# A change to a kernel

A Trainium2 kernel in raw Bass for eight cores. Each change is traced through the code before it is run; then its result is given, and at the end why.

## The inputs

From the reference program:

~~~python
kernel_name = 'mk_dlrm_tower_d1_rec_r8_9a5cf5'
~~~

The reference program's inputs, by name, type and shape, before any split over the cores:

~~~text
dense_ctx: float32 [512, 16]
ids: int32 [512, 48]
tbl_0: float32 [125000, 32]
tbl_1: float32 [1250, 32]
tbl_2: float32 [1000, 32]
tbl_3: float32 [1000, 32]
tbl_4: float32 [125000, 32]
tbl_5: float32 [1250, 32]
tbl_6: float32 [1250, 32]
tbl_7: float32 [1250, 32]
tbl_8: float32 [1250, 32]
tbl_9: float32 [12500, 32]
tbl_10: float32 [1000, 32]
tbl_11: float32 [1250, 32]
tbl_12: float32 [1250, 32]
tbl_13: float32 [1250, 32]
tbl_14: float32 [1000, 32]
tbl_15: float32 [12500, 32]
tbl_16: float32 [12500, 32]
tbl_17: float32 [125000, 32]
tbl_18: float32 [1000, 32]
tbl_19: float32 [12500, 32]
tbl_20: float32 [125000, 32]
tbl_21: float32 [125000, 32]
tbl_22: float32 [12500, 32]
tbl_23: float32 [1250, 32]
tbl_24: float32 [1000, 32]
tbl_25: float32 [1000, 32]
tbl_26: float32 [1000, 32]
tbl_27: float32 [12500, 32]
tbl_28: float32 [1000, 32]
tbl_29: float32 [12500, 32]
tbl_30: float32 [1250, 32]
tbl_31: float32 [125000, 32]
tbl_32: float32 [1250, 32]
tbl_33: float32 [12500, 32]
tbl_34: float32 [1250, 32]
tbl_35: float32 [1000, 32]
tbl_36: float32 [1250, 32]
tbl_37: float32 [12500, 32]
tbl_38: float32 [1250, 32]
tbl_39: float32 [1250, 32]
tbl_40: float32 [1000, 32]
tbl_41: float32 [1000, 32]
tbl_42: float32 [12500, 32]
tbl_43: float32 [1000, 32]
tbl_44: float32 [12500, 32]
tbl_45: float32 [1000, 32]
tbl_46: float32 [1250, 32]
tbl_47: float32 [1000, 32]
W_top1: float32 [208, 512]
b_top1: float32 [512]
W_top2: float32 [512, 256]
b_top2: float32 [256]
W_top3: float32 [256, 1]
L0_rec_W0: float32 [2304, 128]
L0_rec_b0: float32 [128]
L0_rec_W1: float32 [3072, 128]
L0_rec_b1: float32 [128]
~~~

## The kernel

This version passes the check below. Parts that the changes do not touch are left out, as marked.

~~~python
from collections import namedtuple
from contextlib import ExitStack
import numpy as np
import concourse.bass as bass
from concourse import mybir
F32 = mybir.dt.float32
F32R = mybir.dt.float32r
F16 = mybir.dt.float16
I32 = mybir.dt.int32
ALU = mybir.AluOpType
ACT = mybir.ActivationFunctionType
AX_X = mybir.AxisListType.X
CORES = 8
NF, K = 48, 32
BATCH = 512 // CORES
C0, HID = 128, 64
N = 512
TB = N // K
TILES = BATCH // TB
NB = 6
NG = 16
NJ1 = HID // NG
NFB = NF // NB
HALF = N // 2
N1, N2, ND = 512, 256, 16
M1, M2 = N1 // 128, N2 // 128
N_BIAS = 2 + M1 + 2 * M2
O_ROW = 64
LANES0 = O_ROW + NF
X0_ROWS = [slice(0, NF), slice(O_ROW, LANES0)]
SPARE = [slice(NF, O_ROW), slice(LANES0, 128)]
GATHERS0 = TB // 2
QUARTER = HALF // 2
FPG = 128 // TB
GATHERS = NF // FPG
RIDING = len(range(0, 2 * GATHERS0, FPG))
IDS = GATHERS0 + (TILES - 1) * GATHERS - RIDING
XLO = 64
XROWS = XLO + NF
# ... lines 40 to 51 left out
     [0, 1, 2, 3, 4, 5, 12, 14, 17, 30, 31, 32, 33, 38, 40, 41]],
    [[10, 11, 12, 13, 14, 15, 16, 17, 28, 29, 34, 35, 40, 41, 46, 47],
     [4, 5, 24, 25, 26, 27, 30, 31, 32, 33, 36, 37, 38, 39, 42, 43]],
    [[6, 7, 8, 9, 10, 11, 22, 23, 24, 25, 26, 27, 28, 29, 46, 47],
     [0, 1, 2, 3, 4, 5, 36, 37, 38, 39, 40, 41, 42, 43, 44, 45]],
]
NI0 = (NB, 4)
CH0, CH1 = sum(NI0), NB * NJ1
SEL_A1, SEL_A0, SEL_B = 0, NJ1, NJ1 + 2
RAW_A0 = NJ1 * NG
RAW_B = RAW_A0 + 2 * 128
RAW = RAW_B + NB * NFB
W1_LOADS = [slice(0, 2), slice(2, NJ1)]
# ... lines 65 to 76 stand in the diff
        (1, 2, 0, None, 1, 4, 1), (1, 2, 1, None, 1, 4, 1), (1, 2, 2, None, 1, 4, 1), (1, 2, 3, None, 1, 4, 1),
        (1, 3, 0, None, 1, 4, 1), (1, 3, 1, None, 2, 2, 2), (1, 3, 2, None, 1, 4, 1), (1, 3, 3, None, 2, 3, 1),
    ]
    return [Step(q, *p) for q, p in enumerate(plan)]
# ... lines 81 to 88 stand in the diff
GATHER_AFTER = (2, 3, 3, 6, 8, 9, 10, 11, 12)
assert GATHERS_FIRST + len(GATHER_AFTER) == (TILES - 2) * GATHERS
SPLIT_LOTS = [[slice(lot.start, lot.stop - min(s.F for s in STEPS if (s.layer, s.j) == (layer, j)))
               for j, lot in enumerate(lots)] for layer, lots in enumerate(W_LOTS)]
def find(layer, tile, j, half=None):
    return next(s for s in STEPS if (s.layer, s.tile, s.j) == (layer, tile, j) and s.half in (None, half))
def before(kind, q):
    return sum({"D": s.D, "P": s.P, "F": s.F}[kind] for s in STEPS[:max(q, 0)])
def steps_with(kind, q):
    return sum({"D": s.D, "P": s.P}[kind] > 0 for s in STEPS[:max(q + 1, 0)])
def lots_of(count):
# ... lines 100 to 119 stand in the diff
SPLIT_K_IN = {t: find(0, t, 1).q + 3 for t in range(1, TILES)}
SPLIT_X_AFTER = {t: (find(1, 0, 0, 0) if t == 1 else STEPS[find(0, t, 0).q - 3]) for t in range(1, TILES)}
def pair_lanes():
    rows = np.full((2, CH0, 128), -1)
    done = set()
    for j in range(2):
        for i in range(NI0[j]):
            for big_f in range(len(COVER)):
                for lane, g in enumerate(COVER[big_f][j]):
                    f = NB * big_f + i
                    if (min(f, g), max(f, g)) in done:
                        continue
                    done.add((min(f, g), max(f, g)))
                    rows[0, NB * j + i, NFB * lane + big_f] = f * NF + g
                    if f != g:
                        rows[1, NB * j + i, NFB * lane + big_f] = g * NF + f
    assert len(done) == NF * (NF + 1) // 2
    return rows
def selections():
    a0 = np.zeros((128, 2, 128), np.float32)
    a1 = np.zeros((128, NJ1, NG), np.float32)
    b = np.zeros((128, NB, NFB), np.float32)
    for lane in range(128):
        big_g, big_f = divmod(lane, NFB)
        for j in range(2):
            g = COVER[big_f][j][big_g]
            a0[[g, XLO + g], j, lane] = 1
    for big_g in range(NG):
        for j in range(NJ1):
            a1[[NJ1 * big_g + j, HID + NJ1 * big_g + j], j, big_g] = 1
    for big_f in range(NFB):
        for i in range(NB):
            b[[NB * big_f + i, O_ROW + NB * big_f + i], i, big_f] = 1
    return np.concatenate([part.reshape(128, -1) for part in (a1, a0, b)], axis=1).astype(np.float16)
def tower_kernel(nc, tables, ids, select, w0_pairs, bias_w1, dense_t, wt1, wt2, y):
# ... lines 155 to 162 stand in the diff
        rows = sb("rows", [128, IDS], I32)
        x0 = sb("x0", [128, HALF], F32)
        gathered = sb("gathered", [128, TILES - 1, GATHERS * K], F32)
        x_raw = sb("x_raw", [NF, 2, N], F32)
        x_dram = [nc.dram_tensor(f"x_{t}", (GATHERS, FPG, TB, K), F32, kind="Internal").ap() for t in range(TILES)]
        x_stack = sb("x_stack", [128, 2, N], F32R)
        k_stack = sb("k_stack", [128, 2, N], F32R)
        sel = sb("sel", [128, SEL_B, 128], F32R)
        B = sb("B", [128, B_SLOTS, NB, N], F32)
        at = (nc.sbuf_base + 31) // 32 * 32
        c_p = sb("c_p", [128, DEPTH, P_MOST * N], F32)
        lo_p = nc.alloc_sbuf_tensor_at("lo_p", [128, DEPTH, P_MOST * N], F32R, offset=at)
        c_f = sb("c_f", [128, DEPTH, F_MOST * N], F32)
        hi_p = sb("hi_p", [128, DEPTH, P_MOST * N], F32R)
        hi_d = sb("hi_d", [128, DEPTH, D_MOST * N], F32R)
        lo_d = sb("lo_d", [128, DEPTH, D_MOST * N], F32R)
# ... lines 179 to 181 left out
        w_full = [sb("w0_full", [128, CH0, C0], F32),
                  bias_and_w1[:, N_BIAS:].rearrange("p (c n) -> p c n", n=C0)]
        w_hi = [sb("w0_hi", [128, CH0, C0], F32R), sb("w1_hi", [128, CH1, C0], F32R)]
        w_lo = [sb("w0_lo", [128, CH0, C0], F32R), sb("w1_lo", [128, CH1, C0], F32R)]
        r1 = sb("r1", [128, N], F32)
        s0 = sb("s0", [128, BATCH], F32)
        s1 = sb("s1", [128, BATCH], F32)
        wt1_sb = w_full[0][:].rearrange("p c n -> p (c n)")[:, 0:2 * N1].rearrange("p (c n) -> p c n", c=2)
        wt2_sb = sb("wt2_sb", [128, M1, N2], F32)
        h1 = sb("h1", [128, M1, BATCH], F32)
        h2 = sb("h2", [128, M2, BATCH], F32)
        y_sb = sb("y_sb", [1, BATCH], F32)
# ... lines 194 to 209 stand in the diff
            if s.layer and s.tile == TILES - 1:
                return [(z[:, 0:HALF], slice(half * HALF, (half + 1) * HALF)) for half, z in enumerate((z0[1], z0[0]))]
            if s.layer:
                return [(z1[:, c:c + n], slice(0, n))]
# ... lines 214 to 220 stand in the diff
        w1_in = [sem(f"w1_in_{lot}") for lot in range(len(W1_LOADS))]
        mlp_in = sem("mlp_in")
# ... lines 223 to 231 stand in the diff
        x_hi = sem("x_hi")
        x_lo = sem("x_lo")
        x_raw_out = [sem(f"x_raw_out_{t}") for t in range(TILES)]
# ... lines 235 to 241 stand in the diff
        w_hi_ready = [sem("w0_hi_ready"), sem("w1_hi_ready")]
        w_lo_ready = [sem("w0_lo_ready"), sem("w1_lo_ready")]
        A_ready = sem("A_ready")
        prod_d = sem("prod_d")
        prod_p = sem("prod_p")
        prod_f = sem("prod_f")
        hi_d_ready = sem("hi_d_ready")
        hi_p_ready = sem("hi_p_ready")
        lo_d_ready = sem("lo_d_ready")
        lo_p_ready = sem("lo_p_ready")
        used_f = sem("used_f")
        used_d = sem("used_d")
        used_p = sem("used_p")
# ... lines 255 to 263 left out
        h2_psum = sem("h2_psum")
        h2_ready = [sem("h2_ready_act"), sem("h2_ready_dve")]
        y_psum = sem("y_psum")
        y_ready = sem("y_ready")
        y_out = sem("y_out")
        block = ctx.enter_context(nc.Block())
        def relus_before(tile, half=None):
            return (half or 0) if tile == 0 else tile + 1
        def wait_summed(eng, s):
            assert s.P or s.D
            if s.P:
                eng.wait_ge(used_p, steps_with("P", s.q))
# ... lines 276 to 289 stand in the diff
            sp.dma_start(sel_raw, select).then_inc(sel_in, 16)
            sp.dma_start(pairs_raw, w0_pairs.rearrange("p (h s l) -> p h s l", h=2, s=CH0)).then_inc(w0_in, 16)
            def load_w1(n):
                lot = W1_LOADS[n]
                here = slice(N_BIAS + lot.start * NB * C0 if n else 0, N_BIAS + lot.stop * NB * C0)
                sp.dma_start(bias_and_w1[:, here], bias_w1[:, here]).then_inc(w1_in[n], 16)
            sp.wait_ge(x0_in[0], 16 * (GATHERS0 // 2))
            load_w1(0)
            def send_x(t):
                first = RIDING if t == 1 else 0
                if t == 1:
                    sp.wait_ge(x0_in[1], 16 * (GATHERS0 // 2))
                    for e, lanes in enumerate(SPARE):
                        sp.dma_start(x_dram[t][0:RIDING].rearrange("j f b k -> (j f) b k")
                                     .rearrange("(g e) b k -> e b g k", e=2)[e],
                                     x0[lanes, :].rearrange("p (g k) -> p g k", k=K)).then_inc(x_raw_out[t], 16)
                sp.wait_ge(gather_done[t], 16 * (GATHERS - first))
                sp.dma_start(x_dram[t][first:].rearrange("j f b k -> (f b) j k"),
                             gathered[:, t - 1, first * K:].rearrange("p (j k) -> p j k", k=K)
# ... lines 309 to 314 left out
            def load_B(t, p):
                lo, hi = B_PARTS[p]
                if t >= B_SLOTS:
                    sp.wait_ge(prod_f, before("F", find(1, t - B_SLOTS, NJ1 - 1).q + 1))
                sp.dma_start(B[:, t % B_SLOTS, lo:hi, :], x_dram[t].rearrange("j f b k -> (j f) (b k)")
                             .rearrange("(o F i) n -> o F i n", i=NB, o=1)[:, :, lo:hi, :]
                             .to_broadcast([NG, NFB, hi - lo, N])).then_inc(B_in[t][p], 16)
            def place(t):
# ... lines 323 to 325 left out
                load_B(t, 1)
            place(1)
            load_w1(1)
            sp.wait_ge(zeroed, 2)
            sp.dma_start(s0[0:ND, :], dense_t).then_inc(dense_in, 16)
            sp.dma_start(wt2_sb[:], wt2.rearrange("(c p) n -> p c n", p=128)).then_inc(mlp_in, 16)
            for t in range(2, TILES):
                place(t)
            sp.wait_ge(used_f, find(0, TILES - 1, 1).q + 1)
            sp.dma_start(wt1_sb, wt1.rearrange("(c p) n -> p c n", p=128)).then_inc(mlp_in, 16)
            sp.wait_ge(y_ready, 1)
            sp.dma_start(y, y_sb[:]).then_inc(y_out, 16)
# ... lines 338 to 347 stand in the diff
            for g in range(GATHERS0):
                pool.indirect_dma_start(x0[:, g * K:(g + 1) * K], None, tables,
                                        bass.IndirectOffsetOnAxis(rows[:, g:g + 1], 0)
                                        ).then_inc(x0_in[g // (GATHERS0 // 2)], 16)
            def gather(t, j):
                at = GATHERS0 + (t - 1) * GATHERS + j - RIDING
                pool.indirect_dma_start(gathered[:, t - 1, j * K:(j + 1) * K], None, tables,
                                        bass.IndirectOffsetOnAxis(rows[:, at:at + 1], 0)
                                        ).then_inc(gather_done[t], 16)
            def lo_parts(s):
                for lot in lots_of(s.P):
                    pool.wait_ge(hi_p_ready, before("P", s.q) + lot.stop)
                    pool.tensor_tensor(part(lo_p, s, s.P)[:, lot, :], part(c_p, s, s.P)[:, lot, :],
                                       part(hi_p, s, s.P)[:, lot, :].bitcast(F32),
                                       ALU.subtract).then_inc(lo_p_ready, lot.stop - lot.start)
            def split_x(t):
                pool.wait_ge(lo_p_ready, before("P", SPLIT_X_AFTER[t].q + 1))
                pool.wait_ge(x_hi, t)
                pool.tensor_tensor(x_stack[XLO:XROWS, t % 2, :], x_raw[:, t % 2, :],
                                   x_stack[0:NF, t % 2, :].bitcast(F32), ALU.subtract).then_inc(x_lo, 1)
# ... lines 368 to 371 left out
            for _ in range(GATHERS_FIRST):
                gather(*later.pop(0))
            for s in STEPS:
                if s.P:
# ... lines 376 to 379 left out
                for _ in range(GATHER_AFTER.count(s.q)):
                    gather(*later.pop(0))
        @block.scalar
        def _(act):
            act.wait_ge(sel_in, 16)
            act.activation(sel[:, SEL_A1:SEL_A0, :].rearrange("p j (g f) -> p (j g) f", f=NFB),
                           sel_raw[:, 0:RAW_A0].rearrange("p (c o) -> p c o", o=1)
                           .to_broadcast([128, RAW_A0, NFB]), ACT.Copy).then_inc(sel_ready, 1)
            act.activation(sel[:, SEL_A0:SEL_B, :], sel_raw[:, RAW_A0:RAW_B].rearrange("p (s l) -> p s l", s=2),
                           ACT.Copy).then_inc(sel_ready, 1)
            def hi_weights(layer, j):
                lot = SPLIT_LOTS[layer][j]
                if layer:
                    act.wait_ge(w1_in[j // 2], 16)
                else:
# ... lines 395 to 412 stand in the diff
                if t >= 3:
                    act.wait_ge(A_ready, find(0, t - 2, 1).q + 1)
                act.activation(x_stack[0:NF, t % 2, :], x_raw[:, t % 2, :], ACT.Copy).then_inc(x_hi, 1)
            def hi_parts_d(s):
                n = cols(s)[1]
                if s.D:
                    wait_d_free(act, s)
                for d in range(s.D):
                    g = before("D", s.q) + d
# ... lines 422 to 429 stand in the diff
                    act.wait_ge(prod_p, before("P", s.q) + made.stop)
                    act.activation(part(hi_p, s, s.P)[:, lot, :], part(c_p, s, s.P)[:, lot, :],
                                   ACT.Copy).then_inc(hi_p_ready, lot.stop - lot.start)
            def relu_0(t, half=None):
                last = find(0, t, len(NI0) - 1, half)
                c, n = cols(last)
                wait_summed(act, last)
                if t >= 2:
                    act.wait_ge(A_ready, find(1, t - 2, NJ1 - 1).q + 1)
                z = sums_of(last)[0][0]
                act.activation(k_stack[0:HID, t % 2, c:c + n], z[0:HID], ACT.Relu,
                               bias=biases[0:HID, 0:1]).then_inc(k_hi, 1)
                act.wait_ge(k_hi, relus_before(t, half) + 1)
                act.activation(z, z, ACT.Relu, bias=biases[:, 0:1]).then_inc(relu0, 1)
            def relu_1(t, half=None):
                if half == 0:
                    act.wait_ge(half_summed, 1)
                else:
                    wait_summed(act, find(1, t, NJ1 - 1))
                if t:
                    act.wait_ge(sum1, t)
                sums, at = sums_of(find(1, t, NJ1 - 1))[half or 0]
                act.activation(r1[:, at], sums, ACT.Relu, bias=biases[:, 1:2]).then_inc(relu1, 1)
# ... lines 453 to 462 stand in the diff
                if s == find(0, 0, 0, 1):
                    relu_0(0, 0)
                if s == find(1, 0, 0, 1):
                    hi_weights(1, 2)
                if s == find(1, 0, 1, 1):
                    hi_weights(1, 3)
                if s == find(1, 0, 0, 0):
                    relu_0(0, 1)
                for t in range(TILES - 1):
                    if s.q == RELU_1_AFTER[t]:
                        relu_1(t)
            for s in STEPS:
                hi_parts_d(s)
                if s.P:
# ... lines 477 to 487 left out
            for m in range(0, M1, 2):
                act.wait_ge(h1_psum, m + 1)
                act.activation(h1[:, m, :], h1_banks[m][:, 0:BATCH], ACT.Relu,
                               bias=biases[:, 2 + m:3 + m]).then_inc(h1_ready[0], 1)
            act.wait_ge(h2_psum, 1)
            act.activation(h2[:, 0, :], h2_banks[0][:, 0:BATCH], ACT.Relu,
                           bias=biases[:, 2 + M1:3 + M1]).then_inc(h2_ready[0], 1)
            act.wait_ge(y_psum, 1)
            act.activation(y_sb[:], y_bank[0:1, 0:BATCH], ACT.Copy).then_inc(y_ready, 1)
        @block.vector
        def _(dve):
            dve.memset(x_stack[32:64].bitcast(F32), 0.0).then_inc(zeroed, 1)
            dve.memset(s0[0:HID, :], 0.0).then_inc(zeroed, 1)
            def sum_w0(j):
                lot = W_LOTS[0][j]
                dve.wait_ge(w0_in, 16)
                dve.tensor_tensor(w_full[0][:, lot, :], pairs_raw[:, 0, lot, :], pairs_raw[:, 1, lot, :],
                                  ALU.add).then_inc(w0_summed, 1)
            def lo_weights(layer, j):
                lot = SPLIT_LOTS[layer][j]
                if not layer:
                    dve.wait_ge(w0_summed, j + 1)
# ... lines 510 to 524 stand in the diff
                        dve.wait_ge(B_in[s.tile][p], 16)
# ... lines 526 to 554 stand in the diff
                if s == STEPS[0]:
# ... lines 556 to 563 stand in the diff
                    wait_d_free(dve, s)
                for d in range(s.D):
                    g = before("D", s.q) + d
                    dve.wait_ge(hi_d_ready, g + 1)
                    dve.tensor_tensor(part(lo_d, s, s.D)[:, d, :], c_d[g % 2][:, 0:n],
                                      part(hi_d, s, s.D)[:, d, :].bitcast(F32), ALU.subtract).then_inc(lo_d_ready, 1)
            def split_k(t, half=None):
                last = find(0, t, len(NI0) - 1, half)
                c, n = cols(last)
                dve.wait_ge(relu0, relus_before(t, half) + 1)
                dve.tensor_tensor(k_stack[HID:, t % 2, c:c + n], sums_of(last)[0][0][0:HID],
                                  k_stack[0:HID, t % 2, c:c + n].bitcast(F32),
                                  ALU.subtract).then_inc(k_lo, 1)
            def sum_0(t, half=None):
                last = find(0, t, len(NI0) - 1, half)
                c, n = cols(last)
                dve.wait_ge(relu0, relus_before(t, half) + 1)
                dve.tensor_reduce(s0[HID:, t * TB + c // K:t * TB + (c + n) // K],
                                  sums_of(last)[0][0][HID:].rearrange("p (b k) -> p b k", k=K),
                                  AX_X, ALU.add).then_inc(sum0, 1)
            def sum_1(t, half=None):
                first, n = (0, N) if half is None else (half * HALF, HALF)
                dve.wait_ge(relu1, t + (half or 0) + 1)
                dve.tensor_reduce(s1[:, t * TB + first // K:t * TB + (first + n) // K],
                                  r1[:, first:first + n].rearrange("p (b k) -> p b k", k=K),
                                  AX_X, ALU.add).then_inc(sum1, 1)
            dve.wait_ge(sel_in, 16)
            dve.tensor_copy(sel_b0.rearrange("p s (g f) -> p s g f", f=NFB),
                            sel_raw[:, RAW_B:].rearrange("p (s o f) -> p s o f", s=NB, o=1)
                            .to_broadcast([128, NB, NG, NFB])).then_inc(sel_b0_ready, 1)
# ... lines 594 to 597 left out
            def after(s):
                if s == find(0, 0, 1, 1):
                    split_k(0, 0)
                    sum_0(0, 0)
                if s == find(1, 0, 1, 0):
                    split_k(0, 1)
                if s == find(1, 0, 0, 1):
                    sum_0(0, 1)
                for t in range(TILES - 1):
                    if s.q == RELU_1_AFTER[t] + 1:
                        sum_1(t)
                if s.layer and s.j == 0 and 0 < s.tile < TILES - 1:
                    sum_0(s.tile)
                if s.q == SPLIT_K_IN[TILES - 1]:
# ... lines 612 to 619 stand in the diff
                    lo_weights(1, 1)
                if s == find(1, 0, 1, 1):
                    lo_weights(1, 2)
                if s == find(0, 1, 0):
                    lo_weights(1, 3)
                lo_parts_d(s)
                after(s)
            sum_1(TILES - 1, 0)
            sum_1(TILES - 1, 1)
            dve.wait_ge(mlp_in, 16 * 2)
            for m in range(1, M1, 2):
                dve.wait_ge(h1_psum, m + 1)
                dve.tensor_scalar(h1[:, m, :], h1_banks[m][:, 0:BATCH], biases[:, 2 + m:3 + m], 0.0,
                                  ALU.add, ALU.max).then_inc(h1_ready[1], 1)
            dve.wait_ge(h2_psum, 2)
            dve.tensor_scalar(h2[:, 1, :], h2_banks[1][:, 0:BATCH], biases[:, 3 + M1:4 + M1], 0.0,
# ... lines 636 to 691 stand in the diff
                rounds = [[sums] for sums in sums_of(s)] if s == STEPS[-1] else [sums_of(s)]
                def add(sums, weight, products, start=False, stop=False):
                    for z, at in sums:
                        last = pe.matmul(z, weight, products[:, at], start=start, stop=stop)
# ... lines 696 to 709 stand in the diff
                            (0, s.P, hi_p, lo_p, lo_p_ready, before("P", s.q), used_p)):
                        for i in range(count):
                            pe.wait_ge(ready, n_before + i + 1)
                            w = NB * s.j + first + i
                            ends = i == count - 1
                            add(sums, hi_of[:, w, :], part(hi, s, count)[:, i, :])
                            add(sums, hi_of[:, w, :], part(lo, s, count)[:, i, :])
                            last = add(sums, lo_of[:, w, :], part(hi, s, count)[:, i, :],
                                       stop=closes(s) and ends and (first == 0 or not s.P))
                            if ends and used_up:
                                last.then_inc(used, 1)
                            between()
                    if not used_up:
                        last.then_inc(half_summed, 1)
            def h1_of_s0(m):
                pe.matmul(h1_banks[m][:, 0:BATCH], wt1_sb[:, 0, m * 128:(m + 1) * 128], s0[:], start=True, stop=False)
            def start_mlp():
                pe.wait_ge(sum0, relus_before(TILES))
                pe.wait_ge(zeroed, 2)
                pe.wait_ge(dense_in, 16)
                pe.wait_ge(mlp_in, 16 * 2)
                pe.wait_ge(relu0, relus_before(TILES))
                pe.wait_ge(relu1, TILES - 1)
# ... lines 733 to 760 stand in the diff
                        pe.wait_ge(k_lo, relus_before(TILES))
# ... lines 762 to 774 stand in the diff
                chunks(s, between)
            start_mlp()
            pe.wait_ge(relu1, TILES)
            h1_of_s0(M1 - 1)
            pe.wait_ge(sum1, TILES + 1)
            for m in range(M1):
                pe.matmul(h1_banks[m][:, 0:BATCH], wt1_sb[:, 1, m * 128:(m + 1) * 128], s1[:], start=False,
                          stop=True).then_inc(h1_psum, 1)
            pe.wait_ge(lo_d_ready, before("D", len(STEPS)))
            pe.wait_ge(prod_f, before("F", len(STEPS)))
            for c in range(M1):
                pe.wait_ge(h1_ready[c % 2], c // 2 + 1)
                for m in range(M2):
                    last = pe.matmul(h2_banks[m][:, 0:BATCH], wt2_sb[:, c, m * 128:(m + 1) * 128], h1[:, c, :],
                                     start=c == 0, stop=c == M1 - 1)
                    if c == M1 - 1:
                        last.then_inc(h2_psum, 1)
            for m in range(M2):
                pe.wait_ge(h2_ready[m], 1)
                last = pe.matmul(y_bank[0:1, 0:BATCH], wt3_sb[:, m:m + 1], h2[:, m, :], start=m == 0, stop=m == M2 - 1)
            last.then_inc(y_psum, 1)
def kernel(**inputs):
    import concourse.bacc as _bacc
    from concourse.bass_utils import run_bass_kernel_spmd as _run
    tables = [np.asarray(inputs[f"tbl_{f}"]) for f in range(NF)]
    sizes = [t.shape[0] for t in tables]
    starts = np.concatenate([[0], np.cumsum(sizes)[:-1]]).astype(np.int32)
    def by_lane(a):
        quarters = a[:TB].reshape(2, 2, GATHERS0 // 2, NF).transpose(1, 3, 0, 2).reshape(2, NF, GATHERS0)
        riding = a[TB:2 * TB, :RIDING * FPG].reshape(TB, GATHERS0, 2).transpose(2, 0, 1)
        first = np.concatenate([quarters[0], riding[0], quarters[1], riding[1]])
        rest = a[TB:].reshape(TILES - 1, TB, GATHERS, FPG).transpose(3, 1, 0, 2).reshape(128, -1)
        return np.concatenate([first, rest[:, RIDING:]], axis=1)
# ... lines 808 to 810 left out
    w1 = np.asarray(inputs["L0_rec_W1"]).reshape(NFB, NB, NG, NJ1, C0)
    wt1 = np.asarray(inputs["W_top1"])
    nz = HID + C0
    arrays = {
        "tables": np.concatenate(tables),
        "select": selections(),
# ... lines 817 to 828 left out
    bases = by_lane(np.broadcast_to(starts, (BATCH, NF)))
    per_core = []
    for core in range(CORES):
        own = slice(core * BATCH, (core + 1) * BATCH)
# ... lines 833 to 836 left out
    for name, a in {**arrays, **per_core[0]}.items():
        args[name] = nc.dram_tensor(name, a.shape, mybir.dt.from_np(a.dtype), kind="ExternalInput").ap()
# ... lines 839 to 842 left out
~~~

## The check

Each version is built for the chip and then run in the instruction-level simulator with its race detector on. The run must end, and the outputs must be finite and agree with the reference within bounds. A version can fail by a data race, a semaphore race, a deadlock, NaN or inf, wrong values, a read of memory that it has not written, or a refusal by the build. The simulator fills memory that was never written with NaN and refuses most reads of bytes that still belong to an earlier tile. The race detector takes semaphore waits and drains, with what follows from them, as order. Queue order serves between TensorE's matmuls and transposes, except in the row-tile case below; on another engine it does not order a compute instruction's write after an earlier compute instruction's read, whatever the distance. It also counts as data races, when nothing orders them, two engines on one PSUM bank and 32-partition quadrant, reads included; two matmuls from different row tiles of one tiling mode into one bank and quadrant; and two Pool instructions in which different Q7 cores both read or both write the same 16 partitions, the cores being counted from each operand's start partition. A wait on an engine's compute instruction covers its earlier compute instructions. Most reads of SBUF or PSUM bytes last written under another tensor's name are refused, padding included.

## Change 1, to the kernel above

~~~diff
--- before.py
+++ after.py
@@ -65,12 +65,13 @@
 W_LOTS = [[slice(0, NB), slice(NB, CH0)], [slice(NB * j, NB * (j + 1)) for j in range(NJ1)]]
 B_PARTS = [(0, 3), (3, NB)]
 WARM_UP = 14
-B0_PAIRS = (1, 2, 0)
+WARM_UP_BETWEEN = 8
+B0_LOTS = (slice(4, NB), slice(0, 4))
 Step = namedtuple("Step", "q layer tile j half D P F")
 def make_steps():
     plan = [
-        (0, 0, 0, 0, 2, 0, 4), (0, 0, 1, 0, 0, 2, 2), (0, 0, 0, 1, 2, 2, 2), (0, 0, 1, 1, 1, 1, 2),
-        (1, 0, 0, 0, 2, 2, 2), (1, 0, 1, 0, 1, 2, 3), (1, 0, 0, 1, 1, 1, 4), (1, 0, 1, 1, 0, 2, 4),
+        (0, 0, 0, 0, 1, 2, 3), (0, 0, 1, 0, 0, 2, 2), (0, 0, 0, 1, 1, 2, 3), (0, 0, 1, 1, 1, 1, 2),
+        (1, 0, 0, 0, 1, 2, 3), (1, 0, 1, 0, 1, 2, 3), (1, 0, 0, 1, 1, 2, 3), (1, 0, 1, 1, 1, 2, 3),
         (0, 1, 0, None, 1, 3, 2), (0, 1, 1, None, 1, 1, 2), (1, 0, 2, None, 1, 3, 2), (1, 0, 3, None, 2, 2, 2),
         (0, 2, 0, None, 1, 3, 2), (0, 2, 1, None, 1, 2, 1), (1, 1, 0, None, 1, 4, 1), (1, 1, 1, None, 2, 2, 2),
         (1, 1, 2, None, 2, 3, 1), (1, 1, 3, None, 0, 4, 2), (0, 3, 0, None, 2, 3, 1), (0, 3, 1, None, 0, 3, 1),
@@ -81,8 +82,7 @@
 STEPS = make_steps()
 for _s in STEPS:
     assert _s.F >= 1 and _s.D + _s.P + _s.F == (NB if _s.layer else NI0[_s.j])
-assert not STEPS[0].P
-D_MOST, P_MOST, F_MOST = 2, 4, 2
+D_MOST, P_MOST, F_MOST = 2, 4, 3
 DEPTH = 3
 B_SLOTS = 3
 GATHERS_FIRST = 3
@@ -100,20 +100,23 @@
     return [slice(i, min(i + 2, count)) for i in range(0, count, 2)]
 def product_lots(s):
     return lots_of(s.P) if s.P == P_MOST else [slice(0, s.P)]
+def f_lots(s):
+    return [slice(s.F - 2, s.F), slice(0, s.F - 2)] if s == STEPS[0] else [slice(0, s.F)]
 def cols(s):
     return (0, N) if s.half is None else (s.half * HALF, HALF)
+def frees(q):
+    return q - (DEPTH if STEPS[q].half is None else 2 * DEPTH)
 def closes(s):
     return s.j == (NJ1 - 1 if s.layer else len(NI0) - 1)
 A_DEPTH = 3
-MAKE = {s.q: (s.q - A_DEPTH, 0) for s in STEPS}
-MAKE[find(0, 0, 1, 1).q] = (0, 2)
-MAKE[find(1, 0, 0, 0).q] = (find(0, 0, 0, 1).q, 5)
+MAKE = {s.q: (s.q - A_DEPTH, 0) for s in STEPS[find(1, 0, 0, 0).q:]}
+MAKE[find(1, 0, 0, 0).q] = (find(0, 0, 1, 1).q, 2)
 MAKE[find(1, 0, 0, 1).q] = (find(1, 0, 0, 0).q, 5)
 MAKE[find(0, 1, 0).q] = (find(1, 0, 0, 1).q, 2)
 for _t in range(1, TILES):
     for _s in (find(0, _t, 0), find(1, _t, 0)):
         MAKE[_s.q] = max(MAKE[_s.q], (_s.q - A_DEPTH, 4))
-for _s in STEPS[A_DEPTH + 1:]:
+for _s in STEPS[find(1, 0, 1, 0).q:]:
     MAKE[_s.q] = max(MAKE[_s.q], MAKE[_s.q - 1])
 RELU_0_AFTER = {t: find(0, t, 1).q + 2 for t in range(1, TILES)}
 RELU_1_AFTER = [find(1, t, NJ1 - 1).q + 2 for t in range(TILES - 1)]
@@ -155,8 +158,8 @@
     with ExitStack() as ctx:
         def sb(name, shape, dt):
             return ctx.enter_context(nc.sbuf_tensor(name, shape, dt))
-        def bank(name):
-            return ctx.enter_context(nc.psum_tensor(name, [128, N], F32))
+        def bank_pair(name):
+            return ctx.enter_context(nc.psum_tensor(name, [128, 2 * N], F32))
         def sem(name):
             return ctx.enter_context(nc.semaphore(name))
         ids_and_bases = sb("ids_and_bases", [128, 2, IDS], I32)
@@ -194,16 +197,21 @@
         flat_p = c_p[:].rearrange("p a n -> p (a n)")
         sel_raw = flat_p[:, 0:RAW // 2].bitcast(F16)
         pairs_raw = flat_p[:, RAW // 2:RAW // 2 + 2 * CH0 * C0].rearrange("p (h s l) -> p h s l", h=2, s=CH0)
-        x0_parts = hi_p[:, 0, 0:2 * HALF].rearrange("p (h n) -> p h n", h=2)
-        sel_b0 = hi_p[:, 0, 2 * HALF:2 * HALF + NB * 128].rearrange("p (s l) -> p s l", s=NB)
-        z0 = [bank("z0_even"), bank("z0_odd")]
-        z1 = bank("z1")
-        A = [bank(f"A_{i}") for i in range(A_DEPTH)]
-        c_d = [bank("c_d_even"), bank("c_d_odd")]
-        b_banks = [A[2], z0[1], z1]
+        sel_b0 = hi_d[:, DEPTH - 1, 0:NB * 128].rearrange("p (s l) -> p s l", s=NB)
+        a_01 = bank_pair("A_0_1")
+        a_z = bank_pair("A_2_z1")
+        z_c_even = bank_pair("z0_c_d_even")
+        z_c_odd = bank_pair("z0_c_d_odd")
+        A = [a_01[:, 0:N], a_01[:, N:], a_z[:, 0:N]]
+        z1 = a_z[:, N:]
+        z0 = [pair[:, 0:N] for pair in (z_c_even, z_c_odd)]
+        c_d = [pair[:, N:] for pair in (z_c_even, z_c_odd)]
+        first_banks = [[a_01, z_c_even], [a_z, z_c_odd]]
+        def A_of(q):
+            return A[(q - A_DEPTH - 1) % A_DEPTH]
         last = STEPS[-1].q
-        h1_banks = [A[(last - 1) % A_DEPTH], A[(last - 2) % A_DEPTH], z1, z0[1]]
-        h2_banks = [A[last % A_DEPTH], c_d[0]]
+        h1_banks = [A_of(last - 1), A_of(last - 2), z1, z0[1]]
+        h2_banks = [A_of(last), c_d[0]]
         y_bank = c_d[1]
         def sums_of(s):
             c, n = cols(s)
@@ -214,7 +222,10 @@
             return [(z0[s.half if s.tile == 0 else (s.tile + 1) % 2][:, c:c + n], slice(0, n))]
         def part(buffer, s, count, depth=DEPTH):
             n = cols(s)[1]
-            return buffer[:, s.q % depth, 0:count * n].rearrange("p (c n) -> p c n", n=n)
+            at = 0 if s.half is None else s.q // depth % 2 * (buffer.shape[2] // 2)
+            return buffer[:, s.q % depth, at:at + count * n].rearrange("p (c n) -> p c n", n=n)
+        def spread(ap):
+            return ap.rearrange("p c (e n) -> p c e n", e=2)
         ids_in = sem("ids_in")
         sel_in = sem("sel_in")
         w0_in = sem("w0_in")
@@ -223,9 +234,6 @@
         dense_in = sem("dense_in")
         rows_ready = sem("rows_ready")
         x0_in = [sem(f"x0_in_{half}") for half in range(2)]
-        x0_hi = sem("x0_hi")
-        x0_lo = sem("x0_lo")
-        first_rows = sem("first_rows")
         b0_psum = sem("b0_psum")
         b0_ready = sem("b0_ready")
         gather_done = [sem(f"gather_done_{t}") for t in range(TILES)]
@@ -235,7 +243,6 @@
         x_in = [sem(f"x_in_{t}") for t in range(TILES)]
         B_in = [[sem(f"B_in_{t}_{p}") for p in range(len(B_PARTS))] for t in range(TILES)]
         zeroed = sem("zeroed")
-        x0_zeroed = sem("x0_zeroed")
         sel_b0_ready = sem("sel_b0_ready")
         sel_ready = sem("sel_ready")
         w0_summed = sem("w0_summed")
@@ -276,14 +283,14 @@
             else:
                 eng.wait_ge(used_d, steps_with("D", s.q))
         def wait_f_free(eng, s):
-            if s.q >= DEPTH:
-                eng.wait_ge(used_f, s.q - DEPTH + 1)
+            if frees(s.q) >= 0:
+                eng.wait_ge(used_f, frees(s.q) + 1)
         def wait_d_free(eng, s):
-            if steps_with("D", s.q - DEPTH):
-                eng.wait_ge(used_d, steps_with("D", s.q - DEPTH))
+            if steps_with("D", frees(s.q)):
+                eng.wait_ge(used_d, steps_with("D", frees(s.q)))
         def wait_p_free(eng, s):
-            if steps_with("P", s.q - DEPTH):
-                eng.wait_ge(used_p, steps_with("P", s.q - DEPTH))
+            if steps_with("P", frees(s.q)):
+                eng.wait_ge(used_p, steps_with("P", frees(s.q)))
         @block.sync
         def _(sp):
             sp.dma_start(ids_and_bases[:], ids.rearrange("p (h i) -> p h i", h=2)).then_inc(ids_in, 16)
@@ -338,10 +345,6 @@
             sp.wait_ge(y_out, 16)
         @block.gpsimd
         def _(pool):
-            pool.memset(x0_parts[0:O_ROW, :, :].bitcast(F32), 0.0).then_inc(x0_zeroed, 1)
-            pool.wait_ge(x0_zeroed, 1)
-            pool.memset(x0_parts[O_ROW:, :, 0:QUARTER].bitcast(F32), 0.0).then_inc(x0_zeroed, 1)
-            pool.wait_ge(x0_zeroed, 2)
             pool.wait_ge(ids_in, 16)
             pool.tensor_tensor(rows[:], ids_and_bases[:, 0, :], ids_and_bases[:, 1, :], ALU.add).then_inc(rows_ready, 1)
             pool.wait_ge(rows_ready, 1)
@@ -395,18 +398,13 @@
                     act.wait_ge(w0_summed, j + 1)
                 act.activation(w_hi[layer][:, lot, :], w_full[layer][:, lot, :],
                                ACT.Copy).then_inc(w_hi_ready[layer], 1)
-            def x0_hi_part():
-                act.wait_ge(x0_zeroed, 1)
-                act.wait_ge(x0_in[1], 16 * (GATHERS0 // 2))
-                for e, rows_of in enumerate(X0_ROWS):
-                    act.activation(x0_parts[rows_of, 0, e * QUARTER:(e + 1) * QUARTER], x0[rows_of, QUARTER:HALF],
-                                   ACT.Copy).then_inc(x0_hi, 1)
             def copy_b0(half):
-                for place, pair in enumerate(B0_PAIRS):
-                    n = half * (NB // 2) + place
-                    act.wait_ge(b0_psum, n + 1)
-                    act.activation(B[:, 0, 2 * pair:2 * pair + 2, half * HALF:(half + 1) * HALF],
-                                   b_banks[n % 3][:].rearrange("p (i n) -> p i n", i=2), ACT.Copy).then_inc(b0_ready, 1)
+                for place, lot in enumerate(B0_LOTS):
+                    count = lot.stop - lot.start
+                    act.wait_ge(b0_psum, 2 * half + place + 1)
+                    act.activation(B[:, 0, lot, half * HALF:(half + 1) * HALF].rearrange("p i (e n) -> p e i n", e=2),
+                                   first_banks[half][place][:].rearrange("p (e i n) -> p e i n", e=2, n=QUARTER)
+                                   [:, :, 0:count, :], ACT.Copy).then_inc(b0_ready, 1)
             def split_x(t):
                 act.wait_ge(x_in[t], 16)
                 act.wait_ge(zeroed, 1)
@@ -422,8 +420,6 @@
                     act.wait_ge(prod_d, g + 1)
                     act.activation(part(hi_d, s, s.D)[:, d, :], c_d[g % 2][:, 0:n], ACT.Copy).then_inc(hi_d_ready, 1)
             def hi_parts_p(s):
-                if s.q == DEPTH:
-                    act.wait_ge(A_ready, find(0, 0, 1, 1).q + 1)
                 wait_p_free(act, s)
                 for lot in lots_of(s.P):
                     made = next(made for made in product_lots(s) if made.stop >= lot.stop)
@@ -453,10 +449,9 @@
             hi_weights(0, 0)
             hi_weights(0, 1)
             copy_b0(0)
-            x0_hi_part()
+            copy_b0(1)
             def after(s):
                 if s == find(0, 0, 0, 0):
-                    copy_b0(1)
                     hi_weights(1, 0)
                 if s == find(0, 0, 1, 0):
                     hi_weights(1, 1)
@@ -510,15 +505,9 @@
                 dve.wait_ge(w_hi_ready[layer], j + 1)
                 dve.tensor_tensor(w_lo[layer][:, lot, :], w_full[layer][:, lot, :], w_hi[layer][:, lot, :].bitcast(F32),
                                   ALU.subtract).then_inc(w_lo_ready[layer], 1)
-            def x0_lo_part():
-                for e, rows_of in enumerate(X0_ROWS):
-                    dve.wait_ge(x0_hi, e + 1)
-                    here = slice(e * QUARTER, (e + 1) * QUARTER)
-                    dve.tensor_tensor(x0_parts[rows_of, 1, here], x0[rows_of, QUARTER:HALF],
-                                      x0_parts[rows_of, 0, here].bitcast(F32), ALU.subtract).then_inc(x0_lo, 1)
             def wait_B(s, upto):
                 if s.tile == 0:
-                    dve.wait_ge(b0_ready, NB if s.layer else ((s.half or 0) + 1) * (NB // 2))
+                    dve.wait_ge(b0_ready, 4 if s.layer else 2 * (s.half or 0) + 2)
                     return
                 for p, (lo, hi) in enumerate(B_PARTS):
                     if upto > lo:
@@ -526,29 +515,38 @@
             def products(s):
                 c, n = cols(s)
                 dve.wait_ge(A_ready, s.q + 1)
-                a = A[s.q % A_DEPTH][:, 0:n]
-                wide = a.rearrange("p (o n) -> p o n", o=1)
+                if s.q <= A_DEPTH:
+                    a = first_banks[s.half][0][:].rearrange("p (o e n) -> p o e n", o=1, e=2)
+                    a = a[:, :, :, (2 + s.j) * QUARTER:(3 + s.j) * QUARTER]
+                else:
+                    a = A_of(s.q)[:, 0:n].rearrange("p (o e n) -> p o e n", o=1, e=2)
+                def product(out, chunks_of_B):
+                    count = chunks_of_B.stop - chunks_of_B.start
+                    return dve.tensor_tensor(spread(out), spread(B[:, s.tile % B_SLOTS, chunks_of_B, c:c + n]),
+                                             a.to_broadcast([128, count, 2, n // 2]), ALU.mult)
+                def products_f():
+                    first = s.D + s.P
+                    for place, lot in enumerate(f_lots(s)):
+                        if s == STEPS[0]:
+                            dve.wait_ge(b0_ready, place + 1)
+                        product(part(c_f, s, s.F)[:, lot, :], slice(first + lot.start, first + lot.stop)
+                                ).then_inc(prod_f, lot.stop - lot.start)
                 if s == STEPS[0]:
-                    for place, lot in enumerate(lots_of(s.F)):
-                        dve.wait_ge(b0_ready, place + 1)
-                        dve.tensor_tensor(part(c_f, s, s.F)[:, lot, :],
-                                          B[:, 0, s.D + lot.start:s.D + lot.stop, c:c + n],
-                                          wide.to_broadcast([128, lot.stop - lot.start, n]),
-                                          ALU.mult).then_inc(prod_f, lot.stop - lot.start)
+                    products_f()
                 for d in range(s.D):
                     g = before("D", s.q) + d
                     wait_B(s, s.P + d + 1)
                     if g >= 2:
                         dve.wait_ge(lo_d_ready, g - 1)
-                    dve.tensor_tensor(c_d[g % 2][:, 0:n], B[:, s.tile % B_SLOTS, s.P + d, c:c + n], a,
-                                      ALU.mult).then_inc(prod_d, 1)
+                    if g == 1:
+                        dve.wait_ge(b0_ready, 4)
+                    product(c_d[g % 2][:, 0:n].rearrange("p (o n) -> p o n", o=1), slice(s.P + d, s.P + d + 1)
+                            ).then_inc(prod_d, 1)
                 if s.P:
                     wait_B(s, s.P)
                     wait_p_free(dve, s)
                     for lot in product_lots(s):
-                        count = lot.stop - lot.start
-                        dve.tensor_tensor(part(c_p, s, s.P)[:, lot, :], B[:, s.tile % B_SLOTS, lot, c:c + n],
-                                          wide.to_broadcast([128, count, n]), ALU.mult).then_inc(prod_p, count)
+                        product(part(c_p, s, s.P)[:, lot, :], lot).then_inc(prod_p, lot.stop - lot.start)
                 for t in SPLIT_K_IN:
                     if s.q == SPLIT_K_IN[t]:
                         split_k(t)
@@ -556,8 +554,7 @@
                     return
                 wait_B(s, s.D + s.P + s.F)
                 wait_f_free(dve, s)
-                dve.tensor_tensor(part(c_f, s, s.F), B[:, s.tile % B_SLOTS, s.D + s.P:s.D + s.P + s.F, c:c + n],
-                                  wide.to_broadcast([128, s.F, n]), ALU.mult).then_inc(prod_f, s.F)
+                products_f()
             def lo_parts_d(s):
                 n = cols(s)[1]
                 if s.D:
@@ -612,8 +609,6 @@
                     sum_0(TILES - 1)
             for s in STEPS:
                 products(s)
-                if s == STEPS[0]:
-                    x0_lo_part()
                 if s == STEPS[1]:
                     lo_weights(1, 0)
                 if s == STEPS[2]:
@@ -636,56 +631,31 @@
                               ALU.add, ALU.max).then_inc(h2_ready[1], 1)
         @block.tensor
         def _(pe):
-            def from_x0(out, which):
-                matrix = sel[0:LANES0, which, :] if which < SEL_B else sel_b0[0:LANES0, which - SEL_B, :]
-                for h in range(2):
-                    last = pe.matmul(out, matrix, x0_parts[0:LANES0, h, :], start=h == 0, stop=h == 1)
-                return last
-            def select_first(chosen):
-                for e, row in enumerate((0, O_ROW)):
-                    here = slice(row, row + NF)
-                    for out, which, signal in chosen:
-                        matrix = sel[here, which, :] if which < SEL_B else sel_b0[here, which - SEL_B, :]
-                        last = pe.matmul(out[:, e * QUARTER:(e + 1) * QUARTER], matrix.bitcast(F32),
-                                         x0[here, 0:QUARTER], start=True, stop=True)
-                        if e and signal:
-                            last.then_inc(signal, 1)
-                    if not e:
-                        last.then_inc(first_rows, 1)
-                        rows_done[0] += 1
-                        pe.wait_ge(first_rows, rows_done[0])
-            rows_done = [0]
-            def first_pair(place):
-                out = b_banks[place]
-                return [(out[:, i * HALF:(i + 1) * HALF], SEL_B + 2 * B0_PAIRS[place] + i, b0_psum if i else None)
-                        for i in range(2)]
-            def first_A(s):
-                return (A[s.q][:, 0:HALF], SEL_A0 + s.j, A_ready)
+            def select(half):
+                pe.wait_ge(x0_in[half], 16 * (GATHERS0 // 2))
+                for n in (4, 5, 6, 7, 0, 1, 2, 3):
+                    for e, row in enumerate((0, O_ROW)):
+                        here = slice(row, row + NF)
+                        matrix = sel_b0[here, n, :] if n < NB else sel[here, SEL_A0 + n - NB, :]
+                        at = e * N + n % 4 * QUARTER
+                        last = pe.matmul(first_banks[half][n < 4][:, at:at + QUARTER], matrix.bitcast(F32),
+                                         x0[here, half * QUARTER:(half + 1) * QUARTER], start=True, stop=True)
+                    if n in (NB - 1, 3):
+                        last.then_inc(b0_psum, 1)
+                    elif n >= NB:
+                        last.then_inc(A_ready, 1)
             def make_A(s):
-                if s.q >= A_DEPTH:
-                    pe.wait_ge(prod_f, before("F", s.q - A_DEPTH + 1))
-                if s.q == A_DEPTH:
-                    pe.wait_ge(prod_d, STEPS[0].D)
-                out = A[s.q % A_DEPTH]
+                pe.wait_ge(prod_f, before("F", s.q - A_DEPTH + 1))
+                out = A_of(s.q)
                 c, n = cols(s)
                 if s.layer:
                     pe.wait_ge(k_lo, relus_before(s.tile, s.half if s.tile == 0 and s.half is not None else 1) + 1)
                     pe.matmul(out[:, 0:n], sel[:, SEL_A1 + s.j, :], k_stack[:, s.tile % 2, c:c + n],
                               start=True, stop=True).then_inc(A_ready, 1)
-                elif s.tile == 0:
-                    pe.wait_ge(x0_lo, 2)
-                    from_x0(out[:, 0:n], SEL_A0 + s.j).then_inc(A_ready, 1)
                 else:
                     pe.wait_ge(x_lo, s.tile)
                     pe.matmul(out[:], sel[0:XROWS, SEL_A0 + s.j, :], x_stack[0:XROWS, s.tile % 2, :],
                               start=True, stop=True).then_inc(A_ready, 1)
-            def make_b0():
-                pe.wait_ge(x0_lo, 2)
-                for place, pair in enumerate(B0_PAIRS):
-                    pe.wait_ge(b0_ready, place + 1)
-                    for i in range(2):
-                        last = from_x0(b_banks[place][:, i * HALF:(i + 1) * HALF], SEL_B + 2 * pair + i)
-                    last.then_inc(b0_psum, 1)
             def chunks(s, between):
                 w_of, hi_of, lo_of = w_full[s.layer], w_hi[s.layer], w_lo[s.layer]
                 opens = s.j == 0 and not (s.layer and s.half == 1)
@@ -696,14 +666,16 @@
                     return last
                 for sums in rounds:
                     used_up = sums is rounds[-1]
-                    for f in range(s.F):
-                        made = lots_of(s.F)[f // 2].stop if s == STEPS[0] else s.F
+                    made = 0
+                    for lot in f_lots(s):
+                        made += lot.stop - lot.start
                         pe.wait_ge(prod_f, before("F", s.q) + made)
-                        last = add(sums, w_of[:, NB * s.j + s.D + s.P + f, :], part(c_f, s, s.F)[:, f, :],
-                                   start=opens and f == 0)
-                        if used_up and f == s.F - 1:
-                            last.then_inc(used_f, 1)
-                        between()
+                        for f in range(lot.start, lot.stop):
+                            last = add(sums, w_of[:, NB * s.j + s.D + s.P + f, :], part(c_f, s, s.F)[:, f, :],
+                                       start=opens and f == f_lots(s)[0].start)
+                            if used_up and made == s.F and f == lot.stop - 1:
+                                last.then_inc(used_f, 1)
+                            between()
                     pe.wait_ge(w_lo_ready[s.layer], s.j + 1)
                     for first, count, hi, lo, ready, n_before, used in (
                             (s.P, s.D, hi_d, lo_d, lo_d_ready, before("D", s.q), used_d),
@@ -733,28 +705,28 @@
                 pe.wait_ge(prod_f, before("F", len(STEPS) - 1))
                 for m in range(M1 - 1):
                     h1_of_s0(m)
+            def warm_up(bank, count):
+                for _ in range(count):
+                    pe.matmul(bank, sel[:, 0, :], sel[:, 0:N // 128, :].rearrange("p s l -> p (s l)"),
+                              start=True, stop=True)
             pe.wait_ge(sel_ready, 1)
-            for _ in range(WARM_UP):
-                pe.matmul(A[0][:], sel[:, 0, :], sel[:, 0:N // 128, :].rearrange("p s l -> p (s l)"),
-                          start=True, stop=True)
+            warm_up(A[0], WARM_UP)
             pe.wait_ge(sel_ready, 2)
             pe.wait_ge(sel_b0_ready, 1)
-            pe.wait_ge(x0_zeroed, 2)
-            pe.wait_ge(x0_in[0], 16 * (GATHERS0 // 2))
-            select_first([first_A(STEPS[0])] + first_pair(0))
-            select_first(first_pair(1))
-            select_first(first_pair(2) + [first_A(STEPS[1])])
+            select(0)
+            warm_up(A[2], WARM_UP_BETWEEN)
+            select(1)
             for s in STEPS:
                 if s.layer == 0 and s.j == 0:
                     if s.tile:
                         held = 1 if s.tile == 1 else relus_before(s.tile - 1)
                         pe.wait_ge(k_lo, held)
                         pe.wait_ge(sum0, held)
-                    elif s.half:
-                        pe.wait_ge(b0_ready, NB)
+                    else:
+                        pe.wait_ge(b0_ready, 2 * s.half + 2)
                 if s.layer and s.j == 0 and s.half != 1:
                     if s.tile == 0:
-                        pe.wait_ge(b0_ready, NB)
+                        pe.wait_ge(b0_ready, 4)
                     elif s.tile < TILES - 1:
                         pe.wait_ge(relu1, s.tile)
                     else:
@@ -762,13 +734,8 @@
                         pe.wait_ge(sum0, relus_before(TILES))
                 done = [0]
                 def between():
-                    if (s.q, done[0]) == (0, 1):
-                        make_b0()
-                    if (s.q, done[0]) == (0, 2):
-                        pe.wait_ge(b0_ready, NB // 2 + 1)
-                        make_A(STEPS[2])
                     for target in STEPS:
-                        if target.q >= A_DEPTH and MAKE[target.q] == (s.q, done[0]):
+                        if target.q > A_DEPTH and MAKE[target.q] == (s.q, done[0]):
                             make_A(target)
                     done[0] += 1
                 between()
~~~

### Trace

1. Diff, in order.
- Constants: WARM_UP_BETWEEN, B0_LOTS = (4:6, 0:4); the first eight plan rows; F_MOST 2 to 3; the no-P assert for step 0 goes.
- f_lots, frees and MAKE: order of F products, slot reuse, make_A only for q > 3.
- PSUM: eight single banks become four pairs a_01, a_z, z_c_even, z_c_odd. sel_b0 moves from hi_p to hi_d slot 2; x0_parts goes.
- part() gains a half-slot offset; spread() is added.
- Semaphores x0_hi, x0_lo, first_rows and x0_zeroed go, with Pool's memsets.
- ACT: copy_b0 reads pairs; both halves precede the steps; x0_hi_part goes.
- DVE: products read a from first_banks for q <= 3; x0_lo_part goes.
- PE: select(half) replaces select_first, from_x0 and make_b0; second warm-up; b0_ready thresholds become 2 and 4.

2. PSUM space. A pair is 2 x 512 fp32 = 4 KiB, two banks; four pairs make eight banks. No growth.

3. SBUF space. c_f grows from 3*2*512*4 = 12288 to 18432 bytes. The printed tensors, with TILES 4 and IDS 24: index, x0, gathered, x_raw, stacks and sel 18976; B 36864; c_p 24576 (lo_p lies on it); c_f 18432; hi_p 24576; hi_d and lo_d 24576; biases with w1 10+3072 floats, 12328; w0_full 5120; the splits 34816; r1, s0, s1, wt2, h1, h2, y 8448. The sum is 208712, against about 208 KiB = 212992 in the Trainium skill's SBUF page. Lines 179 to 181 are hidden; about 4,100 bytes remain. No overflow shows.

4. part() bounds. c_f's half offset is 1536//2 = 768, and F = 3 takes 3*256 = 768. hi_d: 512, and D = 1 takes 256. c_p: 1024, and P = 2 takes 512. Slots: q = 0 and 3 share slot 0 at different offsets; q = 6 returns to offset 0 with frees(6) = 0. q = 8 is full width in slot 2 with frees(8) = 5, covering q = 2 and 5. Closed.

5. Can step 0's new P product overwrite sel_raw or pairs_raw in c_p? ACT's sel_raw reads finish before `sel_ready` 2, which PE awaits before any A_ready. sum_w0's reads precede w0_summed, which ACT's hi_weights(0, j) awaits before copy_b0, and DVE awaits b0_ready. Ordered.

6. sel_b0 in hi_d slot 2, 768 of 1024 columns. First overwriter: ACT hi_parts_d at q = 2, after prod_d there; DVE's wait_B(half 1) needs b0_ready 4, hence b0_psum 4, the last select. Closed.

7. Data mapping. Sample = half*8 + e*4 + g, lane e, x0 columns half*128 onward. select puts e in bank e of the pair, column n%4*128. `copy_b0` rearranges to (e i n) and takes 0:count: chunks 4,5 from place 0, 0..3 from place 1. DVE's a slice (2+j)*128 gives n = 6 and 7. Values agree.

8. Row tiles. e = 0 reads rows 0:48, e = 1 rows 64:112: two row tiles. `at = e * N + n % 4 * QUARTER` keeps e = 0 in the first bank and e = 1 in the second, so the removed first_rows wait is not needed. The warm-ups use all 128 rows, another mode.

9. When are a pair's writes finished? PE's order is `for n in (4, 5, 6, 7, 0, 1, 2, 3)`. For half 0, n = 4..7 all go to first_banks[0][0] = a_01, in both banks: n = 4 at columns 0 and 512, n = 5 at 128 and 640, n = 6 at 256 and 768, n = 7 at 384 and 896. The increments: `if n in (NB - 1, 3): last.then_inc(b0_psum, 1)`, so b0_psum becomes 1 at n = 5; A_ready becomes 1 at n = 6 and 2 at n = 7; b0_psum 2 comes at n = 3.

10. Question: can a reader touch a_01 while n = 6 or 7 is still writing? ACT's copy_b0(0), place 0, has `act.wait_ge(b0_psum, 2 * half + place + 1)`, that is 1. It then reads columns 0:256 of each a_01 bank on 128 partitions. Only n = 4 and 5 are covered. n = 6 and 7 are issued afterwards by PE with no wait, into the same two banks and all four quadrants. Bytes differ, but the Trainium skill's PSUM page says that disjoint columns of one bank and quadrant still collide, and the check counts it.

11. Does an earlier ACT wait close it? Before copy_b0(0), ACT waits on sel_in and, in hi_weights(0, j), w0_summed from DVE. The printed waits behind those are DMA loads. None follows n = 6 or n = 7, and A_ready is not awaited. The pair stays open, whatever ACT's usual lateness.

12. DVE too: step 0 waits `A_ready, s.q + 1` = 1 (n = 6) and `b0_ready` 1, which follows b0_psum 1. Its first F product reads a_01 columns 256:384 of each bank, while n = 7 writes 384:512 of the same banks. Nothing orders n = 7 before it.

13. Half 1 repeats this: b0_psum 3 rises at n = 5, ACT reads a_z for chunks 4,5, and n = 6, 7 write a_z. DVE's step 2 is held by later counts, since b0_ready 4 follows b0_psum 4 for its D and P products, which come first; that reader closes.

14. Place 1: n = 3 is the last write into z_c_even, so its copy is safe. c_d[0] is written after b0_ready 2 and c_d[1] after `if g == 1` b0_ready 4. z0 is opened after b0_ready 2 or 4. Those shared banks close.

15. z1 is the second bank of a_z, read by DVE in steps 2 and 3. PE opens it at step 4 after prod_f of step 4, behind those products. make_A(4) into A[0] waits prod_f 5, covering steps 0 and 1. Closed.

16. Deadlock: MAKE[4] = (3, 2) waits k_lo 1. split_k(0, 0) follows step 3's lo parts on DVE, needing relu_0(0, 0) from ACT, which depends on steps 0 and 1 on PE. No cycle is seen.

17. Forecast: layout, slots and counts hold, but b0_psum 1 and 3 are raised two matmul groups before the bank pair is fully written, and A_ready 1 one group before. ACT, and DVE in half 0, may read banks that PE still writes, with no ordering path. A PSUM bank conflict, reported as a data race, is the expected first failure.

Verdict before the run: it fails with a data race (chance of passing: 6 in 100).

### Result

The version failed with a data race.

~~~text
PsumBankConflict: PSUM bank conflict (core 0): Activation READ(A_0_1) and the earlier PE WRITE(A_0_1) both use PSUM bank 0, partitions 0-31, and nothing orders them: the earlier instruction is PE instruction #21 and engine Activation is only synchronized with PE instructions through #18.
Prior Instruction I-1034 :  PE Matmult out=[dt.float32@A_0_1_set+384:[[1024, 128], [1, 128]]] in=[dt.float32@x0_set:[[256, 48], [1, 128]], dt.float32@sel_set+640:[[768, 48], [1, 128]]] start_tensor_calc=True stop_tensor_calc=True tile_size=(64, 128) tile_position=(0, 0) 
Current Instruction I-276 : ACT Activation wait:S[b0_psum]>=1 out=[dt.float32@B_set+2048:[[9216, 128], [128, 2], [512, 2], [1, 128]]] in=[dt.float32@A_0_1_set:[[1024, 128], [512, 2], [1, 256]], 0, 1, 0] func=ActivationFunctionType.Copy  update:S[b0_ready]++1
~~~

## Trying a fix

Steps 9 and 10 found it: Activation's `S[b0_psum]>=1` reaches PE #18, n = 5 with e = 1. PE #21 is n = 7 with e = 0, at A_0_1+384. The pair's b0_psum matmul must come last; reordering also mends steps 12 and 13.

~~~diff
--- before.py
+++ after.py
@@ -634,5 +634,5 @@
             def select(half):
                 pe.wait_ge(x0_in[half], 16 * (GATHERS0 // 2))
-                for n in (4, 5, 6, 7, 0, 1, 2, 3):
+                for n in (6, 7, 4, 5, 0, 1, 2, 3):
                     for e, row in enumerate((0, O_ROW)):
                         here = slice(row, row + NF)
~~~

With n = 5 last in its pair, b0_psum 1 and 3 cover all writes to a_01 and a_z. A_ready still rises at n = 6, then n = 7, and DVE's b0_ready 1 now follows both. Addresses and counts are unchanged. The remaining risk is a later fault that the early stop hid, in the half-slot reuse or the left-out lines; the printed waits there appear complete. Chance of passing: 83 in 100.

The patched version passed the check.

The run confirms the one-line reorder in the simulator; the patched version was not run on a chip. It cures the fault: each reader of `a_01` or `a_z` now follows that pair's last selection. It gives up only the overlap of the place 0 copies with n = 6 and 7, and of DVE's first product with n = 7, which was the conflict. Signalling `b0_psum` from a later matmul, after n = 7, would also serve.

## Why change 1 failed

Among PE's matmuls, a count that one of them raises orders a reader only behind that matmul and earlier ones. By the check and the Trainium skill's PSUM page, the unit to guard is the bank and quadrant, whichever columns are read.

Before the change, each pair of B chunks had a bank of its own, and `b0_psum` rose on that bank's last matmul. The A operands of steps 0 and 1 had other banks, and step 2's, written into `A[2]` after a B pair, waited for `b0_ready` 4, which follows that pair's copy.

A chip would be exposed too: by the PSUM page a colliding read raises `PSUM_COLLISION` and mostly returns wrong data.

The trace in hindsight. The forecast was right, and steps 9 and 10 decided it. Step 3's finding that nothing overflows rested on left-out lines 179 to 181. Its sum of 208712 recounts, and the build accepted the kernel.

Step 12's DVE read against n = 7 is a second real opening, which the failing run did not report. In the patched version `A_ready` 1 alone still covers only n = 6; it is the wait for `b0_ready` 1, behind ACT's copy and so behind n = 5, that closes the read. Step 13's half-1 copy is closed by the same order of the loop. The patched version keeps the rest of the layout, and its pass agrees with what steps 4, 6 and 16 found on slots, `sel_b0` and deadlock, in the simulator.

To carry over. When several outputs are packed into one PSUM bank, check that every matmul into that bank and quadrant is ordered either before the reader or after it, not merely the matmuls that write the columns it reads.
